# A change to a kernel

A Trainium2 kernel in raw Bass. Each change is traced through the code before it is run; then its result is given, and at the end why.

## The inputs

The reference program's inputs, by name, type and shape:

~~~text
L0_attn_x: float32 [16, 512, 256]
L0_attn_Wq: float32 [256, 256]
L0_attn_bq: float32 [256]
L0_attn_Wk: float32 [256, 256]
L0_attn_bk: float32 [256]
L0_attn_Wv: float32 [256, 256]
L0_attn_bv: float32 [256]
L0_attn_gamma: float32 [256]
L0_attn_beta: float32 [256]
L0_ffn_router_w: float32 [8, 256]
L0_ffn_experts_bias: float32 [8]
L0_ffn_w1: float32 [8, 256, 512]
L0_ffn_w3: float32 [8, 256, 512]
L0_ffn_w2: float32 [8, 512, 256]
L0_ffn_sw1: float32 [1, 256, 512]
L0_ffn_sw3: float32 [1, 256, 512]
L0_ffn_sw2: float32 [1, 512, 256]
~~~

## The kernel

This version passes the check below. Parts that the changes do not touch are left out, as marked.

~~~python
from contextlib import ExitStack
import concourse.bass as bass
from concourse import mybir
ALU = mybir.AluOpType
ACT = mybir.ActivationFunctionType
AX_X = mybir.AxisListType.X
F32 = mybir.dt.float32
R32 = mybir.dt.float32r
BF16 = mybir.dt.bfloat16
U32 = mybir.dt.uint32
I32 = mybir.dt.int32
P = 128
# ... lines 13 to 52 left out
def attention_phase(nc, t, part_dram, xn_dram, expert_rows, first_results, split_rows, plan):
    B, S, C = t["x"].shape
# ... lines 55 to 57 left out
    NC = C // P
    HT = H // NC
    E = t["rw"].shape[0]
# ... lines 61 to 71 left out
    WHOLE, HALVES = routed_chunks(B * S, E, S)
    CHUNKS = WHOLE + HALVES
    STRIDE = region_rows(B * S, S)
    part_scr = nc.dram_tensor("part_scr", (2, 3, NC, P, S), BF16, kind="Internal").ap()
    mask_scr = nc.dram_tensor("mask_scr", (2, S), BF16, kind="Internal").ap()
    with ExitStack() as ctx:
        def sb(name, shape, dt=F32):
            return ctx.enter_context(nc.sbuf_tensor(name, shape, dt))
        def ps(name, shape, dt=F32):
            return ctx.enter_context(nc.psum_tensor(name, shape, dt))
        def sem(name):
            return ctx.enter_context(nc.semaphore(name))
# ... lines 84 to 93 left out
        wv = [sb(f"wv_{s}", [P, NC, C + E], R32) for s in "hl"]
# ... lines 95 to 102 left out
        xhl = plan["high"][:]
# ... lines 104 to 116 left out
        NH = t["sw1"].shape[2] // P
        with nc.sbuf_tensor("sw_raw", [P, 3, NC * NH * P], F32) as sw_raw:
            pass
        with ExitStack() as lent:
            def lend(name, shape, dt=F32):
                return lent.enter_context(nc.sbuf_tensor(name, shape, dt))
            sw_hid = [lend(f"sw_hid_{k}", [P, NH, S], R32) for k in "hl"]
            sw_up = [lend("sw_up", [P, 2, NC, NH * P], R32), plan["low"]]
            sw_sil, sw_hf = lend("sw_sil", [P, 2, S]), lend("sw_hf", [P, 2, S])
            sw_down = [lend(f"sw_down_{k}", [P, NH, C], R32) for k in "hl"]
# ... lines 127 to 142 left out
        chunk_at_i, chunk_at = sb("chunk_at_i", [P, CHUNKS], I32), sb("chunk_at", [P, 3, CHUNKS])
        free = x_sb[:].rearrange("p t c -> p (t c)")
        after = free[:, 0:CHUNKS * (E - 1)].rearrange("p (r e) -> p r e", e=E - 1)
        chunk_f = free[:, 2 * C:2 * C + 6 * CHUNKS].rearrange("p (a r) -> p a r", r=CHUNKS)
# ... lines 147 to 156 left out
        (w_in, rows_in, consts, consts_dve, w_cut, rw_ps, rw_cut, setup_sem, bcol_ps, bcol_ok, pads, x_in,
# ... lines 158 to 162 left out
         both_ready, ranks_ready, ranks_read, routes_ready, table_ready, chain_route, chain_table, filled, gate_differs, gate_grown) = [sem(n) for n in (
# ... lines 164 to 169 left out
             "filled gate_differs gate_grown").split()]
        (sw_in, sw_high, sw_low, sw_gu_ready, sw_silu, sw_h, sw_hh, sw_hl, sw_hl_late, sw_y_ready, split_stored, sw_copied, sw_stored) = [
            sem(n) for n in ("sw_in sw_high sw_low sw_gu_ready sw_silu sw_h sw_hh sw_hl sw_hl_late sw_y_ready split_stored sw_copied "
                             "sw_stored").split()]
# ... lines 174 to 250 left out
        block = ctx.enter_context(nc.Block())
        @block.sync
        def _(sp):
            end_reg = ctx.enter_context(sp.register("end"))
# ... lines 255 to 319 left out
                await_(sp, mk_stored, 16 * QUARTERS * (b + 1))
                for w, dst in ((0, q_aug[par]), (1, k_aug[par])):
                    sp.dma_start(dst[ROW_MASK:ROW_MASK + 1, heads], mask_scr[w:w + 1].rearrange(
                        "p (o n) -> p o n", o=1).to_broadcast([1, HH, S])).then_inc(aug_loaded[tt], 16)
            def load_neg(b, par, tt):
                await_(sp, nm_ready[tt], b + 1)
                for a in range(2):
                    rows_ = q_aug[par][ROWS_S + a:ROWS_S + a + 1, HH * tt:HH * (tt + 1)].rearrange(
                        "o h (t k n) -> o k (h t) n", t=NT, k=QUARTERS)
                    for k in range(QUARTERS):
                        sp.dma_start(rows_[:, k], negT[Q * k:Q * (k + 1), tt, a]).then_inc(neg_loaded[tt], 16)
            def body(i, par, tail, attend, maxima, project, norm):
                if i == 0:
                    await_(sp, sw_copied, 2)
                    sp.dma_start(first_results[0].rearrange("(t p) c -> p t c", p=P), sw_out[:]).then_inc(sw_stored, 16)
                if i == 1:
                    await_(sp, sw_stored, 16)
                if maxima:
                    await_(sp, st_scored, NU * i)
                    await_(sp, qk_written[1], 16 * 2 * (i + 2))
                    load_aug(i + 1, 1 - par, 1)
                if attend:
                    load_neg(i, par, 1)
                if i == B:
                    for k in range(2):
                        await_(sp, scattered[k], 16 * 2 * NT * (B // 2))
                    await_(sp, filled, 16 * E)
                if tail:
                    await_(sp, o_normed, GROUPS * i)
                    sp.dma_start(part_dram[i - 1].rearrange("(t p) c -> p t c", p=P), y[:]).then_inc(y_stored, 16)
                if project:
                    store_norm(i + 2)
                if norm and (not isinstance(i, int) or i + 4 < B):
                    await_(sp, a_ready, i + 4)
                    load_x(i + 4)
                if project:
                    store_parts(i + 2, 0)
                    await_(sp, qk_written[0], 16 * 2 * (i + 3))
                    store_masks(i + 2)
                if project:
                    if attend:
                        await_(sp, st_scored, NU * i + NU2)
                    load_aug(i + 2, par, 0)
                    store_parts(i + 2, 1)
                for b in scattered_in(i)[2:]:
                    fetch(b)
                if i == B - 2:
                    load_early()
                    load_early_rows()
                if maxima:
# ... lines 370 to 376 stand in the diff
                    fill_ends(range(E))
            iterations(sp, body)
            await_(sp, xn_stored, 16 * B)
            await_(sp, y_stored, 16 * B)
        @block.gpsimd
        def _(pool):
            gp = nc.gpsimd
            gp.memset(identf[:], 1.0).then_inc(consts, 1)
            gp.memset(cmaskf, 0.0).then_inc(consts, 1)
            gp.memset(half[:], 0.5).then_inc(consts, 1)
            gp.memset(one[:], 1.0).then_inc(consts, 1)
            for k, value in enumerate((1.0 / C, LN1_EPS, -1.0)):
                gp.memset(norm_consts[:, k], value).then_inc(consts, 1)
            await_(pool, consts, 7)
            gp.affine_select(out=identf[:], in_=identf[:], compare_op=ALU.is_equal, fill=0.0, base=0,
                             pattern=[[-1, P]], channel_multiplier=1).then_inc(consts, 1)
            gp.affine_select(out=cmaskf[:, 0], in_=cmaskf[:, 0], compare_op=ALU.is_ge, fill=MASKED, base=0,
                             pattern=[[-1, P]], channel_multiplier=1).then_inc(consts, 1)
            gp.affine_select(out=cmaskf[:, 1], in_=cmaskf[:, 1], compare_op=ALU.is_ge, fill=MASKED, base=0,
                             pattern=[[1, P]], channel_multiplier=-1).then_inc(consts, 1)
            for at_, first, rows_, n in ((0, 0, S, WHOLE), (WHOLE, WHOLE * S, S // 2, HALVES)):
                gp.iota(chunk_at_i[:, at_:at_ + n], pattern=[[rows_, n]], base=first, channel_multiplier=0
                        ).then_inc(consts, 1)
            gp.memset(tri, 1.0).then_inc(consts, 1)
            await_(pool, consts, 13)
            gp.affine_select(out=tri, in_=tri, compare_op=ALU.is_ge, fill=0.0, base=-1, pattern=[[1, P]],
                             channel_multiplier=-1).then_inc(consts, 1)
            def scatter(b, tiles):
                await_(pool, routes_ready, b // GB + 1)
                await_(pool, row_in[b % 2], 16 * (b // 2 + 1))
                for n in tiles:
                    for k in range(2):
                        at = plan["slot"][:, k, NT * b + n:NT * b + n + 1]
                        gp.indirect_dma_start(expert_rows, bass.IndirectOffsetOnAxis(ap=at, axis=0), xrow[:, b % 2, n],
                                              None).then_inc(scattered[b % 2], 16)
            def second(b, k):
                u = TILE_ORDER[k]
                await_(pool, qf_ready, 2 * NC * b + k + 1)
                gp.tensor_tensor(r1[:, u], qf[:, u], parts[:, 0, u], ALU.subtract).then_inc(r1_done, 1)
            def third(b, k):
                u = TILE_ORDER[k]
                await_(pool, b1_done, 2 * NC * b + k + 1)
                gp.tensor_tensor(parts[:, 2, u], r1[:, u], parts[:, 1, u], ALU.subtract).then_inc(b2_done, 1)
            s = [sm[:, k] for k in range(20)]
            inverse, eps, minus = (norm_consts[:, k] for k in range(3))
            small_begin, small_mark, small_op, small_end = chain(pool, chain_small, SMALL)
            def fold4(a, b, final):
                small_op(gp.tensor_tensor(tree2[:], a, b, ALU.add))
                t2 = tree2[:].rearrange("p t (a b) -> p t a b", b=2)
                small_op(gp.tensor_tensor(tree3[:], t2[:, :, :, 0], t2[:, :, :, 1], ALU.add))
# ... lines 427 to 502 left out
            def body(i, par, tail, attend, maxima, project, norm):
# ... lines 504 to 539 left out
                if i == -2:
                    for m in range(2, NH):
# ... lines 542 to 550 left out
        def _(act):
# ... lines 552 to 563 left out
            def x_high(b, c):
                await_(act, xt_ps, NC * b + c + 1)
                await_(act, split_stored, 16 * (b - FIRST_SPLIT))
                fn(xhl[:, 0, c], misc[1 - c][:], ACT.Copy).then_inc(xh_done, 1)
# ... lines 568 to 604 left out
            def early_high(q):
                high, _, raw = weight_piece(q, *early_weights(plan, C))
                await_(act, split_stored, 16 * (B - FIRST_SPLIT))
# ... lines 608 to 612 left out
            def body(i, par, tail, attend, maxima, project, norm):
                for s in range(NU):
# ... lines 615 to 618 left out
                    if i == -1 and s == 0:
                        for m in range(2, NH):
# ... lines 621 to 644 left out
                    if i == -2:
                        for m in range(NH):
# ... lines 647 to 662 left out
        def _(dve):
# ... lines 664 to 820 left out
            def x_low(b, c):
                await_(dve, xh_done, NC * b + c + 1)
                vec.tensor_tensor(xhl[:, 1, c], misc[1 - c][:], xhl[:, 0, c].bitcast(F32), ALU.subtract
# ... lines 824 to 963 left out
            def table_lookup(at, kind, skip, dst):
                shape = [P, CHUNKS, E - 1]
                ends, skip = (r[:, 0:E - 1].rearrange("p (o e) -> p o e", o=1).to_broadcast(shape)
                              for r in (ends_at[:, kind], skip))
                at = at.rearrange("p (r o) -> p r o", o=1).to_broadcast(shape)
                table(vec.tensor_tensor(after, at, ends, ALU.is_ge))
                table(vec.tensor_reduce(chunk_f[:, dst], after, AX_X, ALU.add))
                table(vec.tensor_tensor(after, after, skip, ALU.mult))
                table(vec.tensor_reduce(chunk_f[:, dst + 1], after, AX_X, ALU.add))
# ... lines 973 to 1014 left out
            def body(i, par, tail, attend, maxima, project, norm):
                for s in range(NU):
# ... lines 1017 to 1113 left out
                    if i == -1:
                        for m in range(2, NH):
# ... lines 1116 to 1119 left out
        def _(pe):
# ... lines 1121 to 1138 left out
            def project_tile(b, k):
                u = TILE_ORDER[k]
                for c in range(NC):
                    last = three(misc[K_BANK[k]][:], [w[:, c, u] for w in wqk], [xhl[:, a, c] for a in range(2)],
                                 c == 0, c == NC - 1)
                last.then_inc(qk_ps, 1)
            def values(b, q):
                for c in range(NC):
                    last = three(misc[V_BANK[q]][:, 0:C + E], [xhl[:, a, c, P * q:P * (q + 1)] for a in range(2)],
                                 [w[:, c] for w in wv], c == 0, c == NC - 1)
                last.then_inc(v_ps, 1)
            def shared_up(m):
# ... lines 1151 to 1153 left out
                for a in range(2):
                    for c in range(NC):
                        last = three(sw_gu[m % 2][a][:], [sw_up[k][:, a, c, P * m:P * (m + 1)] for k in range(2)],
                                     [xhl[:, k, c] for k in range(2)], c == 0, c == NC - 1)
                last.then_inc(sw_gu_ready, 1)
            def shared_down(h):
# ... lines 1160 to 1163 left out
                for i in range(2):
                    q = 2 * h + i
                    for m in range(NH):
                        last = three(sw_y[:, i], [sw_hid[k][:, m, P * q:P * (q + 1)] for k in range(2)],
                                     [sw_down[k][:, m] for k in range(2)], m == 0, m == NH - 1)
                last.then_inc(sw_y_ready, 1)
            def row_scores(b, par, u):
                if b == 0 and u == 2:
                    await_(pe, sw_h, NH)
# ... lines 1173 to 1295 left out
                    if s == AT_ROWS[2] and attend:
                        if project:
                            await_(pe, v_out, NT * b + 3)
                        output_rows(i, 2)
                    if group_at(i) is not None and project and s == AT_RANK:
                        await_(pe, v_out, NT * (b + 1))
                        await_(pe, o_normed, GROUPS * i + 2)
                        ranks(group_at(i))
                    if group_at(i) is not None and not project and s == AT_RANK_LAST:
                        await_(pe, o_normed, GROUPS * i)
                        ranks(group_at(i))
                    if maxima:
                        row_scores(i + 1, 1 - par, s)
                    if tail and s == 1:
                        weigh(i - 1, 1 - par, GROUPS - 1, PAIRS - 1)
                    if attend:
                        column_scores(i, par, s)
                        for g in range(GROUPS):
                            for pair in range(PAIRS):
                                if last_unit[g, 2 * pair + 1] + 2 == s:
                                    weigh(i, par, g, pair)
            iterations(pe, body)
def ffn_phase(nc, t, part_dram, xn_dram, expert_rows, first_results, split_rows, plan, out):
    B, S, C = t["x"].shape
    E, _, HID = t["w1"].shape
    NT, NC, NH = S // P, C // P, HID // P
    TILES = B * NT
    WHOLE, HALVES = routed_chunks(B * S, E, S)
    CHUNKS = WHOLE + HALVES
    STEPS = CHUNKS + B - 1
    assert CHUNKS % 2 == 1 and WHOLE == 2 * B and HALVES >= 2
    ACC, GOT = 4, 3
    COMPLETED, LATE = {3: (0, 1), 4: (2,), 5: (3,)}, 5
    TWICE = 20
    expert_results = nc.dram_tensor("expert_results", (WHOLE * S + HALVES * S // 2, C), F32, kind="Internal").ap()
    with ExitStack() as ctx:
        def sb(name, shape, dt=F32):
            return ctx.enter_context(nc.sbuf_tensor(name, shape, dt))
        def ps(name, shape, dt=F32):
            return ctx.enter_context(nc.psum_tensor(name, shape, dt))
        def sem(name):
            return ctx.enter_context(nc.semaphore("f_" + name))
        acc = sb("acc", [P, ACC, NT, C])
        with ExitStack() as lent:
            lent_up = [lent.enter_context(nc.sbuf_tensor(f"even_up_{s}", [P, 2, NC, HID], R32))[:] for s in "hl"]
            lent_down = [lent.enter_context(nc.sbuf_tensor(f"even_dn_{s}", [P, NH, C], R32))[:] for s in "hl"]
        got = sb("got", [P, GOT, 2, NT, C])
        early = early_weights(plan, C)
        w_raw = [early[0], sb("w_raw", [P, 3, NC * HID])[:]]
        w_up = [lent_up, [sb(f"w_up_{s}", [P, 2, NC, HID], R32)[:] for s in "hl"], early[1]]
# ... lines 1346 to 1351 stand in the diff
        yo = sb("yo", [P, NT, C])
        rows = sb("rows", [P, 4, NT, C])
        ident = plan["ident"]
        gamma_b, beta_b, fixed = sb("gamma_b", [P, C]), sb("beta_b", [P, C]), sb("fixed", [P, 5, NT])
        junk, vs = sb("junk", [P, NT, C], BF16), sb("vs", [P, NT])
        sm2 = sb("sm2", [P, 9, NT])
        gate = plan["gate"]
        place = plan["place"]
        gu = [ps(f"gu{i}", [P, 2, 512]) for i in range(2)]
        yp = ps("yp", [P, NT, C])
        xt = ps("xt", [P, NC, S])
        outs = [sm2[:, k] for k in range(9)]
        out_y, out_sum, out_res, out_whole = (rows[:, k] for k in range(4))
        w_in = [plan["w_in"], sem("w_in")]
        w_high, w_low, xr_in = plan["w_high"], plan["w_low"], plan["x_in"]
        acc_in = [sem(f"acc_in{i}") for i in range(ACC)]
        gathered = [sem(f"gathered{i}") for i in range(GOT)]
        split_in = [sem(f"split_in{i}") for i in range(2)]
        (xt_ps, xh_done, xl_done, gu_ready, silu_done, h_done, hh_done, hl_done, y_ready, y_out,
         y_stored, stored, first_in, consts, final_chain, final_done, params_in, norm_in, res_in,
         sum_ready, res_ready, row_sums, mean_ready, centred, vs_done, out_chain, y_scaled, norm_read,
         norm_stored, result_in, result_added) = [sem(n) for n in (
             "xt_ps xh_done xl_done gu_ready silu_done h_done hh_done hl_done y_ready y_out "
             "y_stored stored first_in consts final_chain final_done params_in norm_in res_in "
             "sum_ready res_ready row_sums mean_ready centred vs_done out_chain y_scaled norm_read "
             "norm_stored result_in result_added").split()]
        def known(v):
            return isinstance(v, int)
        def width(n):
            return S // 2 if known(n) and WHOLE < n <= CHUNKS else S
        def piece(q, par):
            return weight_piece(q, w_raw[par], w_up[par], w_dn[par])
        def routed(engine, step, written_out=False):
            for n in range(1, 5):
                step(n, n % 2, (n + 1) // 2, 1 if n >= 3 else None)
            if written_out:
                for n in range(5, 2 * B + 1):
                    step(n, n % 2, (n + 1) // 2, (n - 1) // 2)
            else:
                with engine.Fori(2, B) as pair:
                    for odd in range(2):
                        step(pair * 2 + odd + 1, 1 - odd, pair + 1, pair)
            for n in range(WHOLE + 1, CHUNKS + 1):
                step(n, n % 2, None, B if n < WHOLE + 3 else None)
        def shared(step):
            for c in range(2, B):
                step(CHUNKS + c - 1, (CHUNKS + c - 1) % 2, c)
        block = ctx.enter_context(nc.Block())
        @block.sync
        def _(sp):
            expert_reg = ctx.enter_context(sp.register("expert"))
            row_reg = ctx.enter_context(sp.register("row"))
            def load_w(k, par, w1, w3, w2):
                if not known(k) or k >= 2:
                    sp.wait_ge(w_low, (k - 1) * PIECES)
                for a, (w, parts) in enumerate(((w1, NC), (w3, NC), (w2, NH))):
                    sp.dma_start(w_raw[par][:, a].rearrange("p (c n) -> p c n", c=parts),
                                 w.rearrange("(c p) n -> p c n", p=P)).then_inc(w_in[par], 16)
            def load_routed(k, par):
                sp.reg_load(expert_reg, plan["expert"][0:1, bass.ds(k - 1, 1)])
                e = sp.snap(expert_reg)
                load_w(k, par, *(t[n].rearrange("e c n -> (e c) n")[bass.ds(e * t[n].shape[1], t[n].shape[1]), :]
                                 for n in ("w1", "w3", "w2")))
            def chunk_rows(n):
                sp.reg_load(row_reg, plan["row"][0:1, bass.ds(n - 1, 1)])
                row = sp.snap(row_reg)
                return expert_rows[bass.ds(row, width(n)), :]
            def load_x(n, src):
# ... lines 1420 to 1425 stand in the diff
                    sp.wait_ge(stored, 16 * (c - ACC + 1))
                sp.dma_start(acc[:, c % ACC], part_dram[c].rearrange("(t p) c -> p t c", p=P)
                             ).then_inc(acc_in[c % ACC], 16)
            def load_norm(pair):
                sp.wait_ge(norm_read, pair)
                for dst, src in ((out_y, part_dram), (out_sum, xn_dram)):
                    sp.dma_start(dst, src[pair - 1].rearrange("(t p) c -> p t c", p=P)).then_inc(norm_in, 16)
            def load_residual(pair):
                if known(pair) and pair == 1:
                    sp.dma_start(out_whole, first_results[0].rearrange("(t p) c -> p t c", p=P)).then_inc(result_in, 16)
                summed = known(pair) and pair == 2
                if summed:
                    sp.wait_ge(y_stored, 16)
                sp.dma_start(out_res, (first_results if summed else t["x"])[pair - 1].rearrange("(t p) c -> p t c", p=P)
                             ).then_inc(res_in, 16)
            def store_norm(pair):
                sp.wait_ge(norm_read, pair + 1)
                sp.dma_start(part_dram[pair - 1].rearrange("(t p) c -> p t c", p=P), out_whole
                             ).then_inc(norm_stored, 16)
            def store_result(n):
                sp.wait_ge(y_out, n + 1)
                if known(n) and n == 0:
                    sp.dma_start(first_results[1].rearrange("(t p) c -> p t c", p=P), yo[:]).then_inc(y_stored, 16)
                    return
                first = WHOLE * S + (n - 1 - WHOLE) * S // 2 if width(n) < S else (n - 1) * S
                sp.dma_start(expert_results[bass.ds(first, width(n)), :].rearrange("(t p) c -> p t c", p=P),
                             yo[:, 0:width(n) // P]).then_inc(y_stored, 16)
            def store_out(c):
                sp.wait_ge(final_done, c + 1)
                sp.dma_start(out[c].rearrange("(t p) c -> p t c", p=P), acc[:, c % ACC]).then_inc(stored, 16)
            def store_half(h):
                sp.wait_ge(final_done, B + h)
                t_ = slice(NT // 2 * h, NT // 2 * (h + 1))
                sp.dma_start(out[B - 1].rearrange("(t p) c -> p t c", p=P)[:, t_], acc[:, (B - 1) % ACC, t_]
                             ).then_inc(stored, 16)
            def routed_step(n, par, begins, ends):
                early = width(n) < S and n < CHUNKS - 1
                if early:
# ... lines 1464 to 1469 stand in the diff
                if not early and (not known(n) or n < CHUNKS - 1):
                    load_routed(n + 2, par)
                if par == 1 and begins is not None:
                    load_residual(begins)
# ... lines 1474 to 1479 stand in the diff
                        load_acc(k)
                for k in COMPLETED.get(c - 1, ()) if c <= LATE else ():
                    store_out(k)
                    load_acc(k + ACC)
                if c > LATE:
                    for k in COMPLETED.get(LATE, ()) if c == LATE + 1 else ():
                        store_out(k)
                        load_acc(k + ACC)
                    store_out(c - 2)
                    if c - 2 + ACC < B:
                        load_acc(c - 2 + ACC)
            sp.sem_inc(norm_read, 1)
            sp.sem_inc(norm_stored, 16)
            load_x(1, chunk_rows(1))
            load_routed(1, 1)
            sp.dma_start(acc[:, 0], t["x"][1].rearrange("(t p) c -> p t c", p=P)).then_inc(first_in, 16)
            for dst, src in ((gamma_b, t["gamma"]), (beta_b, t["beta"])):
                sp.dma_start(dst[:], src.rearrange("(a n) -> a n", a=1).to_broadcast([P, C])).then_inc(params_in, 16)
            load_x(2, chunk_rows(2))
            load_routed(2, 0)
            routed(sp, routed_step)
            shared(shared_step)
            store_out(B - 2)
            for h in range(2):
                store_half(h)
            sp.wait_ge(stored, 16 * (B + 1))
        @block.gpsimd
        def _(pool):
            gp = nc.gpsimd
            for k, value in enumerate((1.0 / C, LN2_EPS, -0.5, -0.5, 1.5)):
                gp.memset(fixed[:, k], value).then_inc(consts, 1)
            pool.wait_ge(consts, 5)
            def cut_low(k, par, pieces=range(PIECES)):
                if known(k) and k > CHUNKS:
                    return
                for q in pieces:
                    high, low, raw = piece(q, par)
                    pool.wait_ge(w_high, k * PIECES + (q + 1))
                    gp.tensor_tensor(low, raw, high.bitcast(F32), ALU.subtract).then_inc(w_low, 1)
            def gather(c, i):
                if c >= GOT:
                    pool.wait_ge(final_done, c - GOT + 1)
                for k in range(2):
                    at = place[:, k, NT * c + i:NT * c + i + 1]
# ... lines 1524 to 1539 stand in the diff
                pool.wait_ge(norm_in, 32 * pair)
                gp.tensor_tensor(out_sum, out_sum, out_y, ALU.add).then_inc(sum_ready, 1)
            def norm_beta(pair):
                pool.wait_ge(res_in, 16 * pair)
                if known(pair) and pair == 1:
                    pool.wait_ge(result_in, 16)
                    gp.tensor_tensor(out_res, out_res, out_whole, ALU.add).then_inc(result_added, 1)
                    pool.wait_ge(result_added, 1)
                gp.tensor_tensor(out_res, out_res, beta_b[:].rearrange("p (o c) -> p o c", o=1).to_broadcast(
                    [P, NT, C]), ALU.add).then_inc(res_ready, 1)
            def norm_root(pair):
                pool.wait_ge(vs_done, pair)
                gp.tensor_tensor(outs[2], vs[:], fixed[:, 0], ALU.mult).then_inc(out_chain, 1)
                pool.wait_ge(out_chain, 8 * pair - 7)
                gp.tensor_tensor(outs[3], outs[2], fixed[:, 1], ALU.add).then_inc(out_chain, 1)
                pool.wait_ge(out_chain, 8 * pair - 6)
                gp.tensor_tensor(outs[4], outs[3], fixed[:, 2], ALU.pow).then_inc(out_chain, 1)
                pool.wait_ge(out_chain, 8 * pair - 5)
                gp.tensor_tensor(outs[5], outs[4], outs[4], ALU.mult).then_inc(out_chain, 1)
                pool.wait_ge(out_chain, 8 * pair - 4)
                gp.tensor_tensor(outs[6], outs[5], outs[3], ALU.mult).then_inc(out_chain, 1)
                pool.wait_ge(out_chain, 8 * pair - 3)
                gp.tensor_tensor(outs[5], outs[6], fixed[:, 3], ALU.mult).then_inc(out_chain, 1)
                pool.wait_ge(out_chain, 8 * pair - 2)
                gp.tensor_tensor(outs[6], outs[5], fixed[:, 4], ALU.add).then_inc(out_chain, 1)
                pool.wait_ge(out_chain, 8 * pair - 1)
                gp.tensor_tensor(outs[8], outs[6], outs[4], ALU.mult).then_inc(out_chain, 1)
            def norm_end(pair):
                pool.wait_ge(y_scaled, pair)
                pool.wait_ge(res_ready, pair)
                pool.wait_ge(norm_stored, 16 * pair)
                gp.tensor_tensor(out_whole, out_y, out_res, ALU.add).then_inc(norm_read, 1)
            def step(n, par, begins, ends):
                if par == 0 and begins is not None:
                    norm_sum(begins)
                cut_low(n + 1, 1 - par, (0, 1))
                if par == 1 and ends is not None:
                    norm_end(ends)
                if par == 0 and begins is not None:
                    norm_root(begins)
                cut_low(n + 1, 1 - par, range(2, PIECES))
                if par == 0 and begins is not None:
                    norm_beta(begins)
# ... lines 1583 to 1590 stand in the diff
        def _(act):
            fn = nc.scalar.activation
            def cut_high(k, half, pieces):
                if known(k) and k > CHUNKS:
                    return
                for q in pieces:
                    high, _, raw = piece(q, half)
                    if q == 0:
                        act.wait_ge(w_in[half], 24 * (k - half) + 48)
                    fn(high, raw, ACT.Copy).then_inc(w_high, 1)
            def tile(n, par, m):
                act.wait_ge(gu_ready, NH * n + m + 1)
                w = width(n)
                fn(sil[:, m % 2, 0:w], gu[m % 2][:, 0, 0:w], ACT.Silu).then_inc(silu_done, 1)
                act.wait_ge(h_done, NH * n + m + 1)
                fn(hid[par][0][:, m, 0:w], hf[:, m % 2, 0:w], ACT.Copy).then_inc(hh_done, 1)
            def x_high(n, par):
                if known(n) and n > CHUNKS:
                    return
                for c in range(NC):
                    act.wait_ge(xt_ps, NC * n + c + 1)
                    fn(xc[par][:, 0, c, 0:width(n)], xt[:, c, 0:width(n)], ACT.Copy).then_inc(xh_done, 1)
            def first_step():
                tile(0, 0, 0)
                x_high(1, 1)
                for m in range(1, NH):
                    tile(0, 0, m)
                    cut_high(1, 1, (2 * m - 2, 2 * m - 1))
            def routed_step(n, par, begins, ends):
                if width(n) < S:
                    cut_high(n + 1, 1 - par, (0, 1))
                    tile(n, par, 0)
                    x_high(n + 1, 1 - par)
                    cut_high(n + 1, 1 - par, (2, 3))
                    if par == 1 and ends is not None:
                        norm_scale(ends)
                    act.wait_ge(y_ready, n)
                    cut_high(n + 1, 1 - par, (4, 5))
                    tile(n, par, 1)
                    copy_result(n - 1)
                    tile(n, par, 2)
                    tile(n, par, 3)
                    return
                tile(n, par, 0)
                x_high(n + 1, 1 - par)
                cut_high(n + 1, 1 - par, (0, 1))
                if par == 1 and ends is not None:
                    norm_scale(ends)
                if par == 0 and begins is not None:
                    norm_squares(begins)
                if not known(n) or n > 1:
# ... lines 1642 to 1648 left out
            def shared_step(n, par, c):
                tile(n, par, 0)
                if c == 2:
                    copy_result(CHUNKS)
                for m in range(1, NH):
# ... lines 1654 to 1677 left out
        def _(dve):
            vec = nc.vector
            def tile(n, par, m):
                if not known(n) or NH * n + m >= 2:
                    dve.wait_ge(hl_done, NH * n + (m - 1))
                dve.wait_ge(silu_done, NH * n + m + 1)
# ... lines 1684 to 1686 left out
                dve.wait_ge(hh_done, NH * n + m + 1)
                vec.tensor_tensor(hid[par][1][:, m, 0:w], hf[:, m % 2, 0:w], hid[par][0][:, m, 0:w].bitcast(F32),
                                  ALU.subtract).then_inc(hl_done, 1)
            def x_low(n, par):
                if known(n) and n > CHUNKS:
                    return
                for c in range(NC):
                    dve.wait_ge(xh_done, NC * n + c + 1)
                    w = width(n)
                    vec.tensor_tensor(xc[par][:, 1, c, 0:w], xt[:, c, 0:w], xc[par][:, 0, c, 0:w].bitcast(F32),
                                      ALU.subtract).then_inc(xl_done, 1)
            def add_shared(c):
                dve.wait_ge(y_ready, CHUNKS + c)
# ... lines 1700 to 1715 left out
            def first_step():
                tile(0, 0, 0)
                x_low(1, 1)
                for m in range(1, NH):
                    tile(0, 0, m)
            def routed_step(n, par, begins, ends):
                tile(n, par, 0)
                x_low(n + 1, 1 - par)
                if known(n) and n == 1:
# ... lines 1725 to 1727 left out
                for m in range(1, NH):
                    tile(n, par, m)
            def complete(c, k):
                if k == 0:
                    dve.wait_ge(gathered[c % GOT], 16 * 2 * NT * (c // GOT + 1))
                    if 1 < c < B - 1:
                        dve.wait_ge(y_out, CHUNKS + c)
# ... lines 1735 to 1744 left out
            def add_half(h):
                dve.wait_ge(final_chain, B + 1)
                dve.wait_ge(y_ready, STEPS + h)
# ... lines 1748 to 1750 left out
            def shared_step(n, par, c):
# ... lines 1752 to 1759 left out
                for m in range(1, NH):
# ... lines 1761 to 1774 left out
        def _(pe):
            mm, tp = nc.tensor.matmul, nc.tensor.transpose
            PRODUCTS = ((0, 0), (0, 1), (1, 0))
            def transposes(n):
                if known(n) and n > CHUNKS:
                    return
                pe.wait_ge(xr_in, 16 * (n + 1))
                if not known(n) or n:
# ... lines 1783 to 1787 left out
            def up(n, m, par, wpar):
                if not known(n) or NH * n + m >= 2:
                    pe.wait_ge(h_done, NH * n + (m - 1))
                for a in range(2):
                    k = 0
                    for c in range(NC):
                        for x, y in PRODUCTS:
                            last = mm(gu[m % 2][:, a, 0:width(n)], w_up[wpar][x][:, a, c, P * m:P * (m + 1)],
                                      xc[par][:, y, c, 0:width(n)], start=k == 0, stop=k == 3 * NC - 1)
                            k += 1
                last.then_inc(gu_ready, 1)
            def down(n, par, wpar):
                pe.wait_ge(hl_done, NH * (n + 1))
                if not known(n) or n:
                    pe.wait_ge(y_out, n)
                for i in range(width(n) // P):
                    j = 0
                    for m in range(NH):
                        for x, y in PRODUCTS:
                            last = mm(yp[:, i], hid[par][x][:, m, P * i:P * (i + 1)], w_dn[wpar][y][:, m],
                                      start=j == 0, stop=j == 3 * NH - 1)
                            j += 1
                    if known(n) and n == STEPS - 1 and i == NT // 2 - 1:
                        last.then_inc(y_ready, 1)
                last.then_inc(y_ready, 1)
            def routed_step(n, par, begins, ends):
                wpar = SHARED if known(n) and n == 0 else par
                pe.wait_ge(w_low, PIECES * n + 4)
                pe.wait_ge(xl_done, NC * (n + 1))
                up(n, 0, par, wpar)
                transposes(n + 1)
                if not known(n) or n:
                    pe.wait_ge(w_low, PIECES * n)
                    down(n - 1, 1 - par, SHARED if known(n) and n == 1 else 1 - par)
                for m in range(1, NH):
                    up(n, m, par, wpar)
            def shared_step(n, par, c):
                pe.wait_ge(split_in[n % 2], 16 * ((n - CHUNKS - 1) // 2 + 1))
                for m in range(2):
                    up(n, m, par, SHARED)
                if c == 2:
                    pe.wait_ge(w_low, PIECES * (CHUNKS + 1))
                down(n - 1, 1 - par, SHARED if c > 2 else 1 - par)
                for m in range(2, NH):
                    up(n, m, par, SHARED)
            transposes(0)
            routed_step(0, 0, None, None)
            routed(pe, routed_step, written_out=True)
            shared(shared_step)
            down(STEPS - 1, (STEPS - 1) % 2, SHARED)
def program(nc, t, out):
    B, S, C = t["x"].shape
    E, NT = t["rw"].shape[0], S // P
    part_dram = nc.dram_tensor("attention_sum", (B, S, C), F32, kind="Internal").ap()
    xn_dram = nc.dram_tensor("layernorm_rows", (B, S, C), F32, kind="Internal").ap()
# ... lines 1843 to 1849 stand in the diff
          nc.sbuf_tensor("slot_f", [P, 2, B * NT], F32) as slot_f, nc.sbuf_tensor("turns", [P, 4, E], F32) as turns,
          nc.sbuf_tensor("chunk_row", [P, chunks], I32) as chunk_row,
          nc.sbuf_tensor("gate", [P, 5, B * NT], F32) as gate, nc.sbuf_tensor("place", [P, 2, B * NT], U32) as place, nc.sbuf_tensor("ident", [P, P], F32) as ident, nc.sbuf_tensor("early_raw", [P, 4 * 4 * C], F32) as early_raw,
          nc.sbuf_tensor("early_high", [P, 2, C // P, S], R32) as early_high,
          nc.sbuf_tensor("early_low", [P, 2, C // P, 2 * C], R32) as early_low,
          nc.sbuf_tensor("early_down", [P, 2, NT * C], R32) as early_down,
          nc.semaphore("early_w_in") as w_in, nc.semaphore("early_w_high") as w_high,
          nc.semaphore("early_w_low") as w_low, nc.semaphore("early_x_in") as x_in):
        plan = {"slot": slot, "best": best, "expert": chunk_expert, "row": chunk_row, "slot_f": slot_f,
                "turns": turns, "gate": gate, "place": place, "ident": ident, "raw": early_raw, "high": early_high, "low": early_low, "down": early_down,
                "w_in": w_in, "w_high": w_high, "w_low": w_low, "x_in": x_in}
        attention_phase(nc, t, part_dram, xn_dram, expert_rows, first_results, split_rows, plan)
        ffn_phase(nc, t, part_dram, xn_dram, expert_rows, first_results, split_rows, plan, out)
_INS = {"x": "L0_attn_x", "wq": "L0_attn_Wq", "bq": "L0_attn_bq", "wk": "L0_attn_Wk", "bk": "L0_attn_bk",
        "wv": "L0_attn_Wv", "bv": "L0_attn_bv", "gamma": "L0_attn_gamma", "beta": "L0_attn_beta",
        "rw": "L0_ffn_router_w", "rb": "L0_ffn_experts_bias", "w1": "L0_ffn_w1", "w3": "L0_ffn_w3",
        "w2": "L0_ffn_w2", "sw1": "L0_ffn_sw1", "sw3": "L0_ffn_sw3", "sw2": "L0_ffn_sw2"}
def kernel(**inputs):
    import numpy as _np
    import concourse.bacc as _bacc
    from concourse import mybir as _mybir
    from concourse.bass_utils import run_bass_kernel_spmd as _run
    nc = _bacc.Bacc("TRN2", target_bir_lowering=False, num_devices=1)
    arrays, args = {}, {}
    for short, name in _INS.items():
        a = _np.ascontiguousarray(inputs[name])
        arrays[f"in_{name}_dram"] = a
        args[short] = nc.dram_tensor(f"in_{name}_dram", a.shape, _mybir.dt.from_np(a.dtype), kind="ExternalInput").ap()
    out = nc.dram_tensor("out_0_dram", args["x"].shape, F32, kind="ExternalOutput").ap()
    program(nc, args, out)
    r = _run(nc, [arrays], core_ids=[0])
    return r.results[0]["out_0_dram"]
~~~

## The check

Each version is built for the chip and then run in the instruction-level simulator with its race detector on. The run must end, and the outputs must be finite and agree with the reference within bounds. A version can fail by a data race, a semaphore race, a deadlock, NaN or inf, wrong values, a read of memory that it has not written, or a refusal by the build. The simulator fills memory that was never written with NaN and refuses most reads of bytes that still belong to an earlier tile.

## Change 1, to the kernel above

~~~diff
--- before.py
+++ after.py
@@ -370,7 +370,7 @@
                     load_neg(i + 1, 1 - par, 0)
                 if project and i + 2 >= FIRST_SPLIT:
                     await_(sp, xl_done, NC * (i + 3))
-                    sp.dma_start(split_rows[i + 2].bitcast(F32), xhl.bitcast(F32)).then_inc(split_stored, 16)
+                    sp.dma_start(split_rows[i + 2], xhl.bitcast(F32)).then_inc(split_stored, 16)
                 for b in scattered_in(i + 1)[:2]:
                     fetch(b)
                 if i == B - 1:
@@ -1346,6 +1346,8 @@
         w_dn = [lent_down, [sb(f"w_dn_{s}", [P, NH, C], R32)[:] for s in "hl"], early[2]]
         SHARED = 2
         xr = plan["raw"][:, 3 * NC * HID:].rearrange("p (t c) -> p t c", c=C)
+        with ExitStack() as lent:
+            split = [lent.enter_context(nc.sbuf_tensor(f"split{i}", [P, 2, NC, S], F32))[:] for i in range(2)]
         xc = [sb(f"xc{i}", [P, 2, NC, S], R32) for i in range(2)]
         hid = [[sb(f"hid_{s}{i}", [P, NH, S], R32) for s in "hl"] for i in range(2)]
         sil, hf = sb("sil", [P, 2, S]), sb("hf", [P, 2, S])
@@ -1420,6 +1422,9 @@
                 if not known(n) or n:
                     sp.wait_ge(xt_ps, NC * n)
                 sp.dma_start(xr[:, 0:width(n) // P], src.rearrange("(t p) c -> p t c", p=P)).then_inc(xr_in, 16)
+            def load_split(n):
+                sp.wait_ge(gu_ready, NH * (n - 1))
+                sp.dma_start(split[n % 2], split_rows[n - CHUNKS + 1]).then_inc(split_in[n % 2], 16)
             def load_acc(c):
                 sp.wait_ge(norm_stored, 16 * (c + 2))
                 if c >= ACC:
@@ -1464,6 +1469,8 @@
                     load_routed(n + 2, par)
                 if not known(n) or n < CHUNKS - 1:
                     load_x(n + 2, chunk_rows(n + 2))
+                if known(n) and n == CHUNKS:
+                    load_split(n + 1)
                 store_result(n - 1)
                 if par == 1 and begins is not None:
                     load_norm(begins)
@@ -1474,6 +1481,8 @@
                 if par == 0 and ends is not None:
                     store_norm(ends)
             def shared_step(n, par, c):
+                if c < B - 1:
+                    load_split(n + 1)
                 if c == 2:
                     store_result(CHUNKS)
                     for k in range(ACC):
@@ -1524,16 +1533,9 @@
                     gp.indirect_dma_start(got[:, c % GOT, k, i], None, expert_results,
                                           bass.IndirectOffsetOnAxis(ap=at, axis=0)
                                           ).then_inc(gathered[c % GOT], 16)
-            def load_split(n):
-                pool.wait_ge(gu_ready, NH * (n - 1))
-                gp.dma_start(xc[n % 2][:], split_rows[n - CHUNKS + 1]).then_inc(split_in[n % 2], 16)
             def gathers():
-                ahead = 2
                 for p in range(B * NT):
                     after = p // 2 if p < TWICE else p - TWICE // 2
-                    if after >= NH * ahead - 6 and CHUNKS + ahead + 1 < STEPS:
-                        load_split(CHUNKS + ahead + 1)
-                        ahead += 1
                     pool.wait_ge(h_done, NH * (CHUNKS + 1) + NH - 1 + after)
                     gather(p // NT, p % NT)
             def norm_sum(pair):
@@ -1583,8 +1585,6 @@
             cut_low(1, 1)
             pool.wait_ge(params_in, 32)
             routed(pool, step)
-            load_split(CHUNKS + 1)
-            load_split(CHUNKS + 2)
             pool.wait_ge(y_stored, 16 * (CHUNKS + 1))
             gathers()
         @block.scalar
@@ -1843,7 +1843,7 @@
     rows = E * region_rows(B * S, S)
     expert_rows = nc.dram_tensor("expert_rows", (rows, C), F32, kind="Internal").ap()
     first_results = nc.dram_tensor("first_results", (2, S, C), F32, kind="Internal").ap()
-    split_rows = nc.dram_tensor("split_rows", (B, P, 2, C // P, S), R32, kind="Internal").ap()
+    split_rows = nc.dram_tensor("split_rows", (B, P, 2, C // P, S), F32, kind="Internal").ap()
     chunks = sum(routed_chunks(B * S, E, S))
     with (nc.sbuf_tensor("slot", [P, 2, B * NT], U32) as slot, nc.sbuf_tensor("best", [P, 2, B * NT], F32) as best,
           nc.sbuf_tensor("chunk_expert", [P, chunks], I32) as chunk_expert,
~~~

### Trace

1. The hunks, in order.
- Hunk 1: the store into `split_rows[i + 2]` drops the `.bitcast(F32)` on the destination. It touches `xhl` and `split_stored`.
- Hunk 2: two F32 tensors `split0`, `split1` of shape `[P, 2, NC, S]` are opened and closed in a `lent` stack just before `xc0`, `xc1` (R32, same shape).
- Hunk 3: a new `load_split(n)` on SP waits on `gu_ready`, writes `split[n % 2]` and increments `split_in[n % 2]` by 16.
- Hunk 4: `routed_step` calls `load_split(n + 1)` at `n == CHUNKS`.
- Hunk 5: `shared_step` calls `load_split(n + 1)` for `c < B - 1`.
- Hunk 6: the GpSimd `load_split`, which wrote `xc[n % 2]`, is removed, with its calls in `gathers`.
- Hunk 7: the two GpSimd calls after `routed(pool, step)` are removed.
- Hunk 8: `split_rows` changes from R32 to F32.

2. Operand legality. Is either DMA now a cast on SP? The Trainium skill, "DMA: Bandwidth & Descriptors", states that only GpSimd may issue a casting DMA, and that a float32r destination always counts as a cast. The store moves `xhl.bitcast(F32)` into F32 `split_rows`. The load moves F32 `split_rows[...]` of shape `[P, 2, C // P, S]` into F32 `split[n % 2]` of shape `[P, 2, NC, S]`. Types and shapes match on both, so both are plain copies that SP may issue.

3. Space and addresses. `split` is released at the end of its `with`, and `xc` is the next allocation, with the same order, shape and 4-byte element. If released bytes are handed out again at once, `xc0` lies on `split0`, `xc1` lies on `split1`, and the SBUF total does not grow. The two parity indices agree: `split[n % 2]` against `xc[par]` with `par = (CHUNKS + c - 1) % 2 = n % 2`.

4. Which chunks are loaded. The asserts give `WHOLE == 2 * B` and CHUNKS odd. `STEPS = CHUNKS + B - 1`, and shared steps run `n = CHUNKS + c - 1` for c = 2..B-1, so n = CHUNKS+1..STEPS-1.
- Routed step CHUNKS loads n = CHUNKS+1 from `split_rows[2]` into `split[0]`.
- Shared c = 2 loads CHUNKS+2 from `split_rows[3]` into `split[1]`.
- Shared c = 3 loads CHUNKS+3 from `split_rows[4]` into `split[0]`.
- Shared c = B-2 loads CHUNKS+B-2 = STEPS-1 from `split_rows[B - 1]`. Step c = B-1 loads nothing.

Each shared n is loaded once, the same set as the removed code loaded. The test `known(n) and n == CHUNKS` sits in the last Python loop of `routed`, where n is an int.

5. `split_in` counts. PE waits `split_in[n % 2] >= 16 * ((n - CHUNKS - 1) // 2 + 1)`. That is 16 on semaphore 0 for CHUNKS+1, 16 on semaphore 1 for CHUNKS+2, and 32 on semaphore 0 for CHUNKS+3. Can two loads on one semaphore be in flight together? Load n+2 waits `gu_ready >= NH * (n + 1)`, the last `up(n, ...)`, and PE issued that matmul after its wait for load n passed. One DMA per semaphore at a time, so each wait has one way to be met.

6. Write after read on the slot. Load n overwrites the slot of step n-2. `gu_ready >= NH * (n - 1)` means all NH `up` groups of steps 0..n-2 are done. The increment is on the last matmul, and the Trainium skill, "PSUM — Partial Sum Buffer", states that matmuls complete in program order. For n = CHUNKS+1 the slot also took `x_high` and `x_low` writes for CHUNKS-1. PE's `xl_done >= NC * (n + 1)` came before those `up` calls, and `x_low` waited on `xh_done`. Both functions return early for `n > CHUNKS`, so no compute engine writes the slot in the shared steps. The wait is the same line the GpSimd version carried.

7. New waits on the SP queue: can they close a cycle?
- At routed n = CHUNKS, SP waits for `up(CHUNKS - 1, NH - 1)` before `store_result(CHUNKS - 1)`. PE in that step needs `y_out >= CHUNKS - 2` for `down(CHUNKS - 2)`. Any store behind that copy has an index of at most CHUNKS-2, issued in earlier SP steps. Weights and rows for CHUNKS were issued at n = CHUNKS-2.
- At shared c = 2, SP waits for `up(CHUNKS, NH - 1)` before `store_result(CHUNKS)`. That needs `down(CHUNKS - 1)` and `y_out >= CHUNKS - 1`, again behind stores already issued.
- At step c, `load_split(n + 1)` waits for the `up` groups of step n-1, whose load went out at step c-2. From c = 4 on, SP reaches step c+1 only after `store_out` of step c passes `final_done`. For c > LATE that is `complete(c - 2)`, and PE step c+2 is the first to need the load issued at c+1.

The `complete` schedule on DVE and `copy_result` are left out. The printed lines show no cycle.

8. Waits removed from GpSimd. The `gu_ready` waits go. `pool.wait_ge(y_stored, 16 * (CHUNKS + 1))` still orders the gathers behind the stores of `expert_results`. `got` shares bytes with `lent_up` and `lent_down`, last read by `down(CHUNKS - 1)` for the even slot. `h_done >= NH * (CHUNKS + 1) + NH - 1 + after` lies past `up` groups of step CHUNKS+1, which PE issues after that `down`. The line `final_done >= c - GOT + 1` guards slot reuse. These three surviving lines cover the gathers.

9. DRAM side. `split_rows[b]` is written for `i + 2 >= FIRST_SPLIT`, and the load reads indices 2..B-1 as before. ACT waits `split_stored >= 16 * (B - FIRST_SPLIT)` in `early_high`, and the new load waits on `gu_ready` far later in the next block. The definition of FIRST_SPLIT is left out. The indices read are unchanged.

10. Who writes the bytes PE reads, under the name it reads? In a shared step, `up` reads `xc[par][:, y, c, 0:width(n)]` with `width(n) = S`. Before the change, `gp.dma_start(xc[n % 2][:], ...)` wrote the whole tensor under the name `xc`. Now the last writer is the DMA into `split0` or `split1`.

The other lent tensors differ on this point. `got` is written by `gather` under its own name before `complete` reads it, and `lent_up` is written through `piece` before `up` reads it. Here the write is under `split` and the read is under `xc`, with no write to `xc` between.

The simulator refuses most reads of bytes that still belong to another tile. At n = CHUNKS+1, PE passes `split_in[0] >= 16` and the first matmul of `up(CHUNKS + 1, 0, 0, SHARED)` reads `xc0` bytes last written as `split0`. If the two do not alias, `xc0` would hold rows of chunk CHUNKS-1 and the values would be wrong. Step 3 makes aliasing the expected layout.

11. Weighing. Types, counts, reuse waits and queue order close in steps 2 to 9. The read in step 10 occurs on every schedule, at the first shared step, and comes before any output comparison. A build refusal of a float32r matmul operand produced by an F32 DMA is possible, but the Trainium skill does not say so. Wrong values follow only without aliasing. The forecast is a refused read of `xc0`, whose bytes still belong to `split0`.

Verdict before the run: it reads memory that it has not written, or goes out of bounds (chance of passing: 30 in 100).

### Result

The version read memory that it had not written, or went out of bounds.

~~~text
RuntimeError: Attempt to read data for sbuf tensor xc0 (id: 100) accessed memory that's potentially conflicting with
  - split0 (line 1350, 
~~~

## Why change 1 failed

Another version passed the same check. Against the failing version (the hunks that bear on the fault; 2 others are left out):

~~~diff
--- before.py
+++ after.py
@@ -1346,8 +1346,6 @@
         w_dn = [lent_down, [sb(f"w_dn_{s}", [P, NH, C], R32)[:] for s in "hl"], early[2]]
         SHARED = 2
         xr = plan["raw"][:, 3 * NC * HID:].rearrange("p (t c) -> p t c", c=C)
-        with ExitStack() as lent:
-            split = [lent.enter_context(nc.sbuf_tensor(f"split{i}", [P, 2, NC, S], F32))[:] for i in range(2)]
         xc = [sb(f"xc{i}", [P, 2, NC, S], R32) for i in range(2)]
         hid = [[sb(f"hid_{s}{i}", [P, NH, S], R32) for s in "hl"] for i in range(2)]
         sil, hf = sb("sil", [P, 2, S]), sb("hf", [P, 2, S])
@@ -1422,9 +1420,6 @@
                 if not known(n) or n:
                     sp.wait_ge(xt_ps, NC * n)
                 sp.dma_start(xr[:, 0:width(n) // P], src.rearrange("(t p) c -> p t c", p=P)).then_inc(xr_in, 16)
-            def load_split(n):
-                sp.wait_ge(gu_ready, NH * (n - 1))
-                sp.dma_start(split[n % 2], split_rows[n - CHUNKS + 1]).then_inc(split_in[n % 2], 16)
             def load_acc(c):
                 sp.wait_ge(norm_stored, 16 * (c + 2))
                 if c >= ACC:
@@ -1469,8 +1464,6 @@
                     load_routed(n + 2, par)
                 if not known(n) or n < CHUNKS - 1:
                     load_x(n + 2, chunk_rows(n + 2))
-                if known(n) and n == CHUNKS:
-                    load_split(n + 1)
                 store_result(n - 1)
                 if par == 1 and begins is not None:
                     load_norm(begins)
@@ -1481,8 +1474,6 @@
                 if par == 0 and ends is not None:
                     store_norm(ends)
             def shared_step(n, par, c):
-                if c < B - 1:
-                    load_split(n + 1)
                 if c == 2:
                     store_result(CHUNKS)
                     for k in range(ACC):
@@ -1533,9 +1524,16 @@
                     gp.indirect_dma_start(got[:, c % GOT, k, i], None, expert_results,
                                           bass.IndirectOffsetOnAxis(ap=at, axis=0)
                                           ).then_inc(gathered[c % GOT], 16)
+            def load_split(n):
+                pool.wait_ge(gu_ready, NH * (n - 1))
+                gp.dma_start(xc[n % 2][:], split_rows[n - CHUNKS + 1]).then_inc(split_in[n % 2], 16)
             def gathers():
+                ahead = 2
                 for p in range(B * NT):
                     after = p // 2 if p < TWICE else p - TWICE // 2
+                    if after >= NH * ahead - (8 if ahead in (3, 4) else 6) and CHUNKS + ahead + 1 < STEPS:
+                        load_split(CHUNKS + ahead + 1)
+                        ahead += 1
                     pool.wait_ge(h_done, NH * (CHUNKS + 1) + NH - 1 + after)
                     gather(p // NT, p % NT)
             def norm_sum(pair):
@@ -1585,6 +1583,8 @@
             cut_low(1, 1)
             pool.wait_ge(params_in, 32)
             routed(pool, step)
+            load_split(CHUNKS + 1)
+            load_split(CHUNKS + 2)
             pool.wait_ge(y_stored, 16 * (CHUNKS + 1))
             gathers()
         @block.scalar
~~~

The change loads the shared-step rows with `sp.dma_start(split[n % 2], split_rows[n - CHUNKS + 1])`, while `up` still reads `xc[par][:, y, c, 0:width(n)]`. `split0` and `split1` are released at the end of their `with`, and `xc0`, `xc1` are allocated next with the same shape and element size. The message confirms that `xc0` overlaps `split0`. CHUNKS is odd, so the first shared step n = CHUNKS+1 has parity 0. The load writes `split0`, PE passes `split_in[0] >= 16`, and a read of `xc0` meets bytes last written under another name. The message does not name the reader; it is likely the first matmul of `up`.

The rule is the simulator's, stated in the check and the message: it refuses most reads of bytes that still belong to another tensor. The passing kernel also aliases `got` over the lent weights, but `gather` writes `got` under its own name first.

The repair removes `split` and the SP `load_split` and restores `gp.dma_start(xc[n % 2][:], ...)`, so writer and reader share a name: a cure. The waits on `gu_ready` and `split_in` order these bytes on a chip, but the GpSimd load that the change removed had a float32r destination, which the Trainium skill, "DMA: Bandwidth & Descriptors", counts as a cast; the effect of skipping it is not run.

The trace in hindsight. Step 10 decided it: the write went under `split`, the read under `xc`, with no write to `xc` between, and parity 0 first. The message settles step 3's conditional in part: `xc0` overlaps `split0`; it says nothing of `xc1`. It also settles step 11's doubt for this version alone: the build accepted it, with the F32 DMA writing `split0` and `split1` and `up` reading `xc`. Step 7 rested on the left-out `complete` schedule and `copy_result`, step 9 on the left-out FIRST_SPLIT, and step 3 on a guess about the allocator. The absence of a cycle in shared steps after the first is not run, since the refusal likely came at the first shared step.

To carry over. When a load is redirected into a released tensor meant to alias the one the consumer reads, check under which name the bytes are last written before the first read. With a write under the alias, most reads under the live name are refused by the simulator even when the semaphores order the two.
